# A change to a kernel

A Trainium2 kernel in Tile for eight cores. Each change is traced through the code before it is run; then its result is given, and at the end why.

## The inputs

From the reference program:

~~~python
kernel_name = 'mk_perceiver_d1_seqx_r2_0ef1a9'
~~~

The reference program's inputs, by name, type and shape, before any split over the cores:

~~~text
x: bfloat16 [1, 512, 512]
ctx_1024: bfloat16 [1, 8192, 512]
L0_xattn_Wq: bfloat16 [512, 512]
L0_xattn_bq: bfloat16 [512]
L0_xattn_Wk: bfloat16 [512, 512]
L0_xattn_bk: bfloat16 [512]
L0_xattn_Wv: bfloat16 [512, 512]
L0_xattn_bv: bfloat16 [512]
L0_xattn_We: bfloat16 [512, 512]
L0_xattn_be: bfloat16 [512]
L0_attn_W_qkva: bfloat16 [1536, 512]
L0_attn_gamma: bfloat16 [512]
L0_ffn_gate_w: bfloat16 [16, 512]
L0_ffn_w1: bfloat16 [16, 512, 512]
L0_ffn_w2: bfloat16 [16, 512, 512]
L0_ffn_shared_gu: bfloat16 [1024, 512]
L0_ffn_shared_down: bfloat16 [512, 512]
~~~

## The kernel

This version passes the check below. Parts that the changes do not touch are left out, as marked.

~~~python
import concourse.bass as bass
import concourse.tile as tile
from concourse import mybir
BF = mybir.dt.bfloat16
F32 = mybir.dt.float32
I32 = mybir.dt.int32
ACT = mybir.ActivationFunctionType
ALU = mybir.AluOpType
AX = mybir.AxisListType
GROUPS = [list(range(8))]
SCALE = 1.0 / (32.0 ** 0.5)
LN_EPS = 1e-5
BIG = 1e26
MAGIC = float(0x5F3759DF)
TINY = LN_EPS * 1e-24 / 512.0
def input_shard_spec():
    every = ("core_a", "core_b", "hbm")
    return {
        "ctx_1024": (None, every, None),
        "L0_ffn_w1": (every, None, None),
        "L0_ffn_w2": (every, None, None),
    }
def kernel(tc, ins, outs):
# ... lines 24 to 26 left out
    with tc.sbuf_pool(name="sb", bufs=1) as sb, \
            tc.psum_pool(name="ps", bufs=1, reuse_waits="tile") as psp, \
# ... lines 29 to 31 left out
        def T(shape, dt, name):
            key = (name, *shape)
            if key not in kept:
                kept[key] = sb.tile(shape, dt, name=name)
            return kept[key]
        names = [0]
        def bank(b, shape=(128, 512)):
            names[0] += 1
            return psp.tile(list(shape), F32, name=f"b{names[0]}", offset=b * 2048)
        ring = [7]
        turn = [0]
        def ps_tile():
            turn[0] += 1
            return bank(ring[turn[0] % len(ring)])
# ... lines 46 to 57 left out
        dnT = T([128, 4, 512], BF, "dnT")
        gwT = T([128, 4, 16], BF, "gwT")
        def wslice(key, lo, hi):
            return ins[key][:, lo:hi].rearrange("(k p) e -> p k e", p=128)
        def xload(c):
            nc.sync.dma_start(out=xt[c][:], in_=x[c * 256:(c + 1) * 256, :].rearrange("(q p) d -> p q d", p=128))
# ... lines 64 to 82 left out
        identb = T([128, 128], BF, "identb")
# ... lines 84 to 90 left out
        bq, be, gam = (bcol[:, 4 * i:4 * i + 4] for i in range(3))
# ... lines 92 to 103 left out
        sel = sel2[:, 0, 0:16]
        own = T([128, 16], BF, "own")
        nc.gpsimd.tensor_copy(own[:], identb[:, bass.ds(pid * 16, 16)])
        def make_sel():
            self32 = T([128, 16], F32, "self32")
            nc.vector.tensor_reduce(out=self32[:], in_=identb[:].rearrange("p (r a) -> p a r", a=16), axis=AX.X, op=ALU.add)
            nc.vector.tensor_copy(sel, self32[:])
            nc.vector.tensor_copy(sel2[:, 1, 16:32], self32[:])
        epsb = T([128, 1], F32, "epsb")
        nc.vector.memset(epsb[:], LN_EPS)
        def warm(n, t):
            for i in range(n):
                nc.tensor.matmul(t[:, 0:128], lhsT=ones[:], rhs=ones[:], start=True, stop=True)
        def bc(ap, n=4):
            return ap.unsqueeze(1).to_broadcast([128, n, ap.shape[-1]])
# ... lines 119 to 131 left out
        def biases(t):
            nc.tensor.matmul(t[:, 0:16], lhsT=braw[:], rhs=identb[0:16, 0:16], start=True, stop=True)
            nc.vector.tensor_copy(bcol[:], t[:, 0:16])
            nc.vector.tensor_copy(bvh[:], bcol[:, 12:16])
# ... lines 136 to 139 left out
        def x_stats(c, q):
            st = T([128, 2, 6], F32, f"bn{c}")
            nc.vector.bn_stats(out=st[:, q, :], in_=xt[c][:, q, :])
            nc.vector.bn_aggr(out=mv[c][:, q, :], in_=st[:, q, :])
        def x_rstd(c):
            nc.scalar.activation(rstd[c][:], mv[c][:, :, 1], ACT.Ln, bias=epsb[:])
            nc.scalar.activation(rstd[c][:], rstd[c][:], ACT.Exp, scale=-0.5)
        def x_norm(c):
            for q in range(2):
                nc.vector.tensor_scalar(out=xn0[c][:, q, :], in0=xt[c][:, q, :], scalar1=mv[c][:, q, 0:1],
                                        scalar2=rstd[c][:, q:q + 1], op0=ALU.subtract, op1=ALU.mult)
        def x_turn(c, half, t, eng="dve"):
            for i in range(2):
                m = 2 * half + i
                for q in range(2):
                    nc.tensor.matmul(t[:, i * 256 + q * 128:i * 256 + (q + 1) * 128], lhsT=xn0[c][:, q, m * 128:(m + 1) * 128],
                                     rhs=identb[:], start=(i == 0 and q == 0), stop=(i == 1 and q == 1))
            dst = xc[c][:, 2 * half:2 * half + 2, :].rearrange("p m t -> p (m t)")
            if eng == "act":
                nc.scalar.activation(dst, t, ACT.Identity)
            else:
                nc.vector.tensor_copy(dst, t)
        def q_proj(pairs, t):
            for i, (c, g) in enumerate(pairs):
                for k in range(4):
                    nc.tensor.matmul(t[:, i * 256:(i + 1) * 256], lhsT=wq[:, k, g * 128:(g + 1) * 128], rhs=xc[c][:, k, :],
                                     start=(i == 0 and k == 0), stop=(i == len(pairs) - 1 and k == 3))
            (c, g), n = pairs[0], len(pairs)
            nc.vector.tensor_scalar(out=qT[:, g, c:c + n, :].rearrange("p c t -> p (c t)"), in0=t[:, 0:n * 256],
                                    scalar1=bq[:, g:g + 1], scalar2=None, op0=ALU.add)
        def k_proj(g, h, t, eng="dve"):
            for k in range(4):
                nc.tensor.matmul(t, lhsT=wk[:, k, g * 128:(g + 1) * 128], rhs=ctxT[h][:, k, :], start=(k == 0), stop=(k == 3))
            dst = kT[:, g, h * 512:(h + 1) * 512]
            if eng == "act":
                nc.scalar.activation(dst, t, ACT.Identity)
            else:
                nc.vector.tensor_copy(dst, t)
        def v_proj(g, h, t):
            for i in range(4):
                for k in range(4):
                    nc.tensor.matmul(t[:, i * 128:(i + 1) * 128], lhsT=ctxT[h][:, k, i * 128:(i + 1) * 128],
                                     rhs=wv[:, k, g * 128:(g + 1) * 128], start=(i == 0 and k == 0), stop=(i == 3 and k == 3))
            nc.vector.tensor_copy(vaug[:, 4 * h:4 * h + 4, 4 * g:4 * g + 4, 0:32],
                                  t.rearrange("p (i h e) -> p i h e", i=4, h=4))
# ... lines 185 to 187 left out
        rw = [T([128, 2, 16], F32, f"rw_{c}") for c in range(2)]
        r4 = [[T([128, 512], BF, f"r4_{c}_{q}") for q in range(2)] for c in range(2)]
        r5 = [[T([128, 512], BF, f"r5_{c}_{q}") for q in range(2)] for c in range(2)]
        every = [t for c in range(2) for t in (*r1[c], r2[c], r3[c], rw[c], *r4[c], *r5[c])]
        def scores(i, c, g, ktp, safe=False):
            ts = [bank(2 * ((2 * i + pr) % 3), (128, 2, 2, 256)) for pr in range(2)]
            for kt in range(2):
                for pr in range(2):
                    for hh in range(2):
                        j = 2 * pr + hh
                        ko = (2 * ktp + kt) * 128
                        nc.tensor.matmul(ts[pr][:, hh, kt, :], lhsT=kT[32 * j:32 * j + 32, g, ko:ko + 128],
                                         rhs=qT[32 * j:32 * j + 32, g, c, :], start=not safe or kt == 0, stop=not safe)
            if safe:
                for j in range(4):
                    for kt in range(2):
                        nc.tensor.matmul(ts[j // 2][:, j % 2, kt, :], lhsT=pick[32 * j:32 * j + 32, 4 * g + j, :],
                                         rhs=mT[c][32 * j:32 * j + 32, :],
                                         start=False, stop=kt == 1)
            ps = []
            for pr in range(2):
                p = pp.tile([128, 2, 2, 256], BF, name="P")
                nc.scalar.activation(p[:], ts[pr][:], ACT.Exp, scale=SCALE)
                ps.append(p)
            return ps
        def av(g, ktp, pr, p, acc):
            for kt in range(2):
                for hh in range(2):
                    j = 2 * pr + hh
                    for qc in range(2):
                        first = ktp == 0 and pr == 0 and kt == 0 and hh == 0 and qc == 0
                        last = ktp == 3 and pr == 1 and kt == 1 and hh == 1 and qc == 1
                        nc.tensor.matmul(acc[:, qc, j, :], lhsT=p[:, hh, kt, qc * 128:(qc + 1) * 128],
                                         rhs=vaug[:, 2 * ktp + kt, 4 * g + j, :], start=first, stop=last)
        def finish_group(c, g, acc, cc, sems):
            ob = T([128, 2, 2, 128], BF, f"ob{c}_{g}")
            nc.vector.tensor_copy(ob[:, :, 0, :].rearrange("p q (h e) -> p q h e", e=32), acc[:, :, :, 0:32])
            dst = ob[:, :, 1, :].rearrange("p q (h e) -> p q h e", e=32)
            if g == 3:
                nc.vector.tensor_copy(dst, acc[:, :, :, 32:33].to_broadcast([128, 2, 4, 32]))
            else:
                sb4 = T([128, 2, 4, 1], BF, f"sb4_{c}_{g}")
                nc.vector.tensor_copy(sb4[:], acc[:, :, :, 32:33])
                nc.gpsimd.tensor_copy(dst, sb4[:].to_broadcast([128, 2, 4, 32]))
            inc = cc.remote_dma_broadcast_einops(
                r1[c][g][:].rearrange("p q v e -> p (q v e)"), ob[:].rearrange("p q v e -> p (q v e)"),
                remote_sem=sems[g], rearrange="R (S a) f -> S (R a) f")
            cc.wait_inc(sems[g], inc, acquire=[r1[c][g][:]])
        an = [T([128, 4, 32], BF, f"an{c}") for c in range(2)]
        u = [T([128, 4, 32], F32, f"u{c}") for c in range(2)]
        def merge(c, gs):
            n = len(gs)
            po = ps_tile()
            for i, g in enumerate(gs):
                r = r1[c][g]
                for v in range(2):
                    for q in range(2):
                        o = (v * n + i) * 32 + 16 * q
                        nc.tensor.matmul(po[:, o:o + 16], lhsT=r[:, q, v, :], rhs=sel,
                                         start=(i == 0 and q == 0 and v == 0), stop=(i == n - 1 and q == 1 and v == 1))
            w = n * 32
            rs = T([128, w], F32, f"rS{c}_{gs[0]}")
            sl = slice(gs[0], gs[-1] + 1)
            nc.vector.reciprocal(rs[:], po[:, w:2 * w])
            nc.vector.tensor_tensor(out=an[c][:, sl, :].rearrange("p g t -> p (g t)"), in0=po[:, 0:w], in1=rs[:], op=ALU.mult)
            nc.vector.tensor_tensor(out=u[c][:, sl, :].rearrange("p g t -> p (g t)"), in0=po[:, w:2 * w], in1=rs[:], op=ALU.max)
        xb = [T([128, 4, 2, 16], F32, f"xb{c}") for c in range(2)]
        xbc = [T([128, 4, 32], F32, f"xbc{c}") for c in range(2)]
        xbh = T([128, 4, 2, 32], BF, "xbh")
        wem = T([128, 4, 128], BF, "wem")
        def own_x(t):
            for m in range(4):
                for k in range(4):
                    nc.tensor.matmul(t[:, 256 + m:257 + m], lhsT=we[:, k, m * 128:(m + 1) * 128], rhs=bvh[:, k:k + 1],
                                     start=(m == 0 and k == 0), stop=False)
            for c in range(2):
                for m in range(4):
                    for q in range(2):
                        o = ((c * 4 + m) * 2 + q) * 16
                        nc.tensor.matmul(t[:, o:o + 16], lhsT=xt[c][:, q, m * 128:(m + 1) * 128], rhs=own[:],
                                         start=False, stop=(o == 240))
            nc.vector.tensor_tensor(out=be2[:], in0=t[:, 256:260], in1=be, op=ALU.add)
            for c in range(2):
                nc.vector.tensor_tensor(out=xb[c][:].rearrange("p m q a -> p m (q a)"),
                                        in0=t[:, c * 128:(c + 1) * 128].rearrange("p (m s) -> p m s", m=4),
                                        in1=be2[:].unsqueeze(2).to_broadcast([128, 4, 32]), op=ALU.add)
                nc.vector.tensor_copy(xbh[:, :, c, :], xb[c][:].rearrange("p m q a -> p m (q a)"))
        def centre_x(t):
            for m in range(4):
                nc.tensor.matmul(t[:, 0:64], lhsT=ones[:], rhs=xbh[:, m].rearrange("p c t -> p (c t)"), start=(m == 0), stop=(m == 3))
            for c in range(2):
                nc.vector.tensor_tensor(out=xbc[c][:], in0=xb[c][:].rearrange("p m q a -> p m (q a)"),
                                        in1=bc(t[:, c * 32:(c + 1) * 32]), op=ALU.subtract)
        def we_mean(g):
            s = T([128, 1], F32, f"wes{g}")
            nc.vector.tensor_reduce(out=s[:], in_=we[:, g, :], axis=AX.X, op=ALU.add)
            nc.vector.tensor_scalar(out=wem[:, g, :], in0=s[:].to_broadcast([128, 128]), scalar1=-1.0 / 512.0, scalar2=None,
                                    op0=ALU.mult)
        eps2 = {}
        for tag, val in (("a", TINY * 2.0 ** 42), ("f", LN_EPS)):
            eps2[tag] = T([128, 1], F32, "eps2" + tag)
            nc.vector.memset(eps2[tag][:], val)
        ln21 = T([128, 1], F32, "ln21")
        nc.vector.memset(ln21[:], 21.0 * 0.6931471805599453)
        def out_proj(c, gs, xp, first, last):
            for g in gs:
                for m in range(4):
                    wm = we[:, g, m * 128:(m + 1) * 128]
                    a = an[c][:, g, :]
                    nc.tensor.matmul(xp[:, m * 32:(m + 1) * 32], lhsT=wm, rhs=a, start=(first and g == gs[0] and m == 0), stop=False)
                    nc.tensor.matmul(xp[:, m * 32:(m + 1) * 32], lhsT=wem[:, g, :], rhs=a, start=False, stop=(last and m == 3 and g == gs[-1]))
        def out_plain(c, xq):
            for g in range(4):
                for m in range(4):
                    nc.tensor.matmul(xq[:, m * 32:(m + 1) * 32], lhsT=we[:, g, m * 128:(m + 1) * 128], rhs=an[c][:, g, :],
                                     start=(g == 0 and m == 0), stop=(g == 3 and m == 3))
        X = [{}, {}]
        def v3(ap):
            return ap.rearrange("p (m t) -> p m t", m=4)
        def inv_std(c, tag, st):
            rs = T([128, 32], F32, f"rs{tag}{c}")
            if c == 0 and tag == "a":
                v = T([128, 32], F32, f"v{tag}{c}")
                nc.vector.tensor_scalar(out=v[:], in0=st[:, 0:32], scalar1=0.0 if tag == "a" else LN_EPS, scalar2=TINY,
                                        op0=ALU.add, op1=ALU.max)
                rsqrt(rs[:], v[:], 32, f"{tag}{c}")
            else:
                up = 2.0 ** 42 if tag == "a" else 1.0
                nc.scalar.activation(rs[:], st[:, 0:32], ACT.Ln, scale=up, bias=eps2[tag][:])
                nc.scalar.activation(rs[:], rs[:], ACT.Exp, scale=-0.5, bias=ln21[:] if tag == "a" else 0.0)
            return rs
        def square_mean(c, tag, d):
            sq = T([128, 4, 32], BF, f"sq{tag}{c}")
            nc.vector.tensor_tensor(out=sq[:], in0=d[:], in1=d[:], op=ALU.mult)
            X[c]["sq" + tag] = sq
        def mean_mm(src):
            st = ps_tile()
            for m in range(4):
                nc.tensor.matmul(st[:, 0:32], lhsT=ones[:], rhs=src[:, m], start=(m == 0), stop=(m == 3))
            return st
        def s1_first(c, gs):
            X[c]["xp"] = ps_tile()
            out_proj(c, gs, X[c]["xp"], True, gs[-1] == 3)
        def s1_last(c):
            d = X[c]["d"] = T([128, 4, 32], F32, f"d{c}")
            nc.vector.tensor_tensor(out=d[:], in0=v3(X[c]["xp"][:, 0:128]), in1=xbc[c][:], op=ALU.add)
            square_mean(c, "a", d)
        def s2(c):
            d = X[c]["d"]
            st = mean_mm(X[c]["sqa"])
            rs = inv_std(c, "a", st)
            xn = X[c]["xn"] = T([128, 4, 32], BF, f"xn{c}")
            nc.vector.scalar_tensor_tensor(out=xn[:], in0=bc(rs[:]), scalar=TINY ** -0.5, in1=d[:], op0=ALU.min, op1=ALU.mult)
        def s2_x1(c):
            x1 = X[c]["x1"] = T([128, 4, 32], F32, f"x1_{c}")
            xq = ps_tile()
            out_plain(c, xq)
            nc.vector.tensor_tensor(out=x1[:], in0=v3(xq[:, 0:128]), in1=xb[c][:].rearrange("p m q a -> p m (q a)"), op=ALU.add)
        def s3(c, cc, sems):
            for _ in s3_parts(c, cc, sems):
                pass
        def s3_parts(c, cc, sems):
            xn = X[c]["xn"]
            if len(ring) > 2:
                ha, hv, hq = (ps_tile()[:, 0:128] for _ in range(3))
            else:
                hp = ps_tile()
                ha, hv, hq = (hp[:, i * 128:(i + 1) * 128] for i in range(3))
            for j, (h, e0) in enumerate(((ha, 8), (hv, 4), (hq, 0))):
                if j == 2 and c == 0:
                    yield
                for i in range(4):
                    for k in range(4):
                        lone = len(ring) > 2
                        nc.tensor.matmul(h[:, i * 32:(i + 1) * 32], lhsT=wqg[:, k, (e0 + i) * 128:(e0 + i + 1) * 128], rhs=xn[:, k, :],
                                         start=(i == 0 and k == 0 and (lone or j == 0)),
                                         stop=(i == 3 and k == 3 and (lone or j == 2)))
            tz = T([128, 4, 2, 16], F32, f"tz{c}")
            a, a0 = az[c], a0z[c]
# ... lines 367 to 369 left out
            tv = tz[:].rearrange("p m q t -> p (m q) t")
            nc.vector.tensor_scalar(out=a[:, :, 1:16], in0=tv[:, :, 1:16], scalar1=0.5, scalar2=0.5, op0=ALU.mult, op1=ALU.add)
            nc.vector.tensor_scalar(out=a0[:, :, 0:1], in0=tv[:, :, 0:1], scalar1=0.5, scalar2=0.5, op0=ALU.mult, op1=ALU.add)
            a2 = a[:].rearrange("p s t -> p (s t)")
            nc.vector.tensor_tensor_scan(out=yl, data0=a2, data1=hv,
                                         initial=0.0, op0=ALU.mult, op1=ALU.add)
            nc.vector.tensor_tensor_scan(out=pl, data0=a2, data1=a0[:].rearrange("p s t -> p (s t)"),
                                         initial=0.0, op0=ALU.mult, op1=ALU.add)
            cy = T([128, 16], F32, f"cy{c}")
            nc.vector.tensor_copy(cy[:], ypl[:].rearrange("p v (s t) -> p (v s) t", t=16)[:, :, 15])
            inc = cc.remote_dma_broadcast_einops(r2[c][:], cy[:], remote_sem=sems[4], repeat="R p f -> S p R f")
            cc.wait_inc(sems[4], inc, acquire=[r2[c][:]])
            X[c]["gate"] = pl, yl, hq
            if c == 0:
                s3_tail(c)
        def s3_tail(c):
            pl, yl, hq = X[c]["gate"]
            x1 = X[c]["x1"]
            nc.vector.tensor_tensor(out=yl, in0=yl, in1=hq, op=ALU.mult)
            nc.vector.tensor_tensor(out=pl, in0=pl, in1=hq, op=ALU.mult)
            nc.vector.tensor_tensor(out=yl, in0=yl, in1=x1[:].rearrange("p m t -> p (m t)"), op=ALU.add)
            X[c]["pl"], X[c]["yl"] = pl, yl
            if c == 1:
                nc.vector.tensor_copy(yaz[1][:, :, 0], carry[0][:, :, 16])
        def s4(c):
            pa, ya = paz[c], yaz[c]
            rr = r2[c][:].rearrange("p r (v m q) -> p v m q r", v=2, m=4, q=2)
            nc.vector.tensor_copy(pa[:, :, 1:17].rearrange("p m (q r) -> p m q r", q=2), rr[:, 0])
            nc.vector.tensor_copy(ya[:, :, 1:17].rearrange("p m (q r) -> p m q r", q=2), rr[:, 1])
            nc.vector.tensor_tensor_scan(out=carry[c][:].rearrange("p m s -> p (m s)"),
                                         data0=pa[:].rearrange("p m s -> p (m s)"),
                                         data1=ya[:].rearrange("p m s -> p (m s)"),
                                         initial=0.0, op0=ALU.mult, op1=ALU.add)
            x2 = X[c]["x2"] = T([128, 4, 32], F32, f"x2_{c}")
            mine = carry[c][:, :, 0:16].rearrange("p m (q r) -> p m q r", q=2)[:, :, :, bass.ds(pid, 1)]
            nc.vector.tensor_tensor(out=x2[:].rearrange("p m (q t) -> p m q t", q=2),
                                    in0=X[c]["pl"].rearrange("p (m q t) -> p m q t", m=4, q=2),
                                    in1=mine.to_broadcast([128, 4, 2, 16]), op=ALU.mult)
            yl = v3(X[c]["yl"])
            x2h = X[c]["x2h"] = T([128, 4, 32], BF, f"x2h{c}")
            nc.vector.tensor_tensor(out=x2h[:], in0=x2[:], in1=yl, op=ALU.add)
            nc.vector.tensor_tensor(out=x2[:], in0=x2[:], in1=yl, op=ALU.add)
        def s5(c, between=lambda: None):
            x2 = X[c]["x2"]
            mt = mean_mm(X[c]["x2h"])
            between()
            d3 = X[c]["d3"] = T([128, 4, 32], F32, f"d{c}")
            nc.vector.tensor_tensor(out=d3[:], in0=x2[:], in1=bc(mt[:, 0:32]), op=ALU.subtract)
            square_mean(c, "f", d3)
            x2l = X[c]["x2l"] = T([128, 4, 32], BF, f"x2l{c}")
            nc.gpsimd.tensor_tensor(out=x2l[:], in0=x2[:], in1=X[c]["x2h"][:], op=ALU.subtract)
        def s6(c, cc, sems, between=lambda: None):
            d3 = X[c]["d3"]
            st = mean_mm(X[c]["sqf"])
            between()
            rs = inv_std(c, "f", st)
            xf = X[c]["xf"] = T([128, 4, 32], F32, f"xf{c}")
            xh = X[c]["xh"] = T([128, 4, 32], BF, f"xh{c}")
            nc.vector.tensor_tensor(out=xh[:], in0=d3[:], in1=bc(rs[:]), op=ALU.mult)
            inc = cc.remote_dma_broadcast_einops(r3[c][:].rearrange("p r m t -> p r (m t)"), xh[:].rearrange("p m t -> p (m t)"),
                                                 remote_sem=sems[5], repeat="R p f -> S p R f")
            cc.wait_inc(sems[5], inc, acquire=[r3[c][:]])
            nc.vector.tensor_tensor(out=xf[:], in0=d3[:], in1=bc(rs[:]), op=ALU.mult)
        def s7_router(c):
            xf = X[c]["xf"]
            lg = ps_tile()
            for k in range(4):
                nc.tensor.matmul(lg[0:32, 0:16], lhsT=xf[:, k, :], rhs=gwf[:, k, :], start=(k == 0), stop=(k == 3))
            t8 = T([32, 8], F32, f"t8{c}")
            lgs = T([32, 16], F32, f"lgs{c}")
            nc.vector.tensor_copy(lgs[:], lg[0:32, 0:16])
            nc.vector.max(out=t8[:], in_=lgs[:])
            nm = T([32, 1], F32, f"nm{c}")
            nc.vector.tensor_scalar(out=nm[:], in0=t8[:, 0:1], scalar1=-1.0, scalar2=None, op0=ALU.mult)
            ex = T([32, 16], F32, f"ex{c}")
            X[c]["router"] = lgs, t8, nm, ex
        def s7_exp(c):
            lgs, t8, nm, ex = X[c]["router"]
            nc.scalar.activation(ex[:], lgs[:], ACT.Exp, bias=nm[:])
        def s7_weights(c, cc, sems):
            lgs, t8, nm, ex = X[c]["router"]
            wt = T([32, 16], F32, f"wt{c}")
            ws = T([32, 1], F32, f"ws{c}")
            nc.vector.scalar_tensor_tensor(out=wt[:], in0=lgs[:], scalar=t8[:, 3:4], in1=ex[:], op0=ALU.is_ge, op1=ALU.mult)
            nc.vector.tensor_reduce(out=ws[:], in_=wt[:], axis=AX.X, op=ALU.add)
            nc.vector.reciprocal(ws[:], ws[:])
            nc.vector.tensor_scalar(out=wt[:], in0=wt[:], scalar1=ws[:, 0:1], scalar2=None, op0=ALU.mult)
            inc = cc.remote_dma_broadcast_einops(rw[c][:], wt[:], remote_sem=sems[6], repeat="R (q a) f -> S (R a) q f",
                                                 sizes={"a": 16})
            cc.wait_inc(sems[6], inc, acquire=[rw[c][:]])
        def s7_shared(c):
            xh = X[c]["xh"]
            gp = ps_tile()
            for i in range(8):
                for k in range(4):
                    nc.tensor.matmul(gp[:, i * 32:(i + 1) * 32], lhsT=guT[:, k, i * 128:(i + 1) * 128], rhs=xh[:, k, :],
                                     start=(i == 0 and k == 0), stop=(i == 7 and k == 3))
            X[c]["gp"] = gp
        def s7_sh(c):
            gp = X[c]["gp"]
            sg = T([128, 128], F32, f"sg{c}")
            sh = X[c]["sh"] = T([128, 4, 32], BF, f"sh{c}")
            nc.scalar.activation(sg[:], gp[:, 0:128], ACT.Silu)
            nc.vector.tensor_tensor(out=sh[:].rearrange("p m t -> p (m t)"), in0=sg[:], in1=gp[:, 128:256], op=ALU.mult)
        def s8(c, n, t=None):
            e, i2 = divmod(n, 2)
            if n == 0:
                X[c]["hid"] = T([128, 2, 4, 256], BF, f"hid{c}")
            h = ps_tile() if t is None else t
            for i in range(2):
                for k in range(4):
                    io = (2 * i2 + i) * 128
                    nc.tensor.matmul(h[:, i * 256:(i + 1) * 256], lhsT=w1T[e][:, k, io:io + 128],
                                     rhs=r3[c][:, :, k, :].rearrange("p r (q a) -> p q r a", a=16),
                                     start=(i == 0 and k == 0), stop=(i == 1 and k == 3))
            X[c]["h", n] = h
        def s8_hid(c, n):
            e, i2 = divmod(n, 2)
            nc.scalar.activation(X[c]["hid"][:, e, 2 * i2:2 * i2 + 2].rearrange("p i t -> p (i t)"), X[c]["h", n][:], ACT.Silu)
        def s9_w(c):
            wmy = X[c]["wmy"] = T([128, 2, 2], F32, f"wmy{c}")
            nc.vector.tensor_copy(wmy[:], rw[c][:, :, bass.ds(pid * 2, 2)])
        def s9(c, q, e):
            hid = X[c]["hid"]
            o = X[c]["o", q, e] = ps_tile()
            for i in range(4):
                nc.tensor.matmul(o[:], lhsT=hid[:, e, i, 128 * q:128 * q + 128], rhs=w2T[e][:, i, :],
                                 start=(i == 0), stop=(i == 3))
        def s9_scale(c, q):
            o0 = X[c]["o0", q] = pp.tile([128, 512], F32, name="s")
            nc.scalar.activation(o0[:], X[c]["o", q, 0][:], ACT.Identity, scale=X[c]["wmy"][:, q, 0:1])
        def s9_send(c, q, cc, sems):
            pt = T([128, 512], BF, f"pt{c}_{q}")
            nc.vector.scalar_tensor_tensor(out=pt[:], in0=X[c]["o", q, 1][:], scalar=X[c]["wmy"][:, q, 1:2],
                                           in1=X[c]["o0", q][:], op0=ALU.mult, op1=ALU.add)
            inc = cc.remote_dma_broadcast_einops(r4[c][q][:], pt[:], remote_sem=sems[7 + q], rearrange="R (S a) f -> S (R a) f")
            cc.wait_inc(sems[7 + q], inc, acquire=[r4[c][q][:]])
        def s10x(c):
            fp = X[c]["fp"] = bank(6 + c)
            for m in range(4):
                for part in ("x2h", "x2l"):
                    nc.tensor.matmul(fp[0:32, m * 128:(m + 1) * 128], lhsT=X[c][part][:, m, :], rhs=identb[:],
                                     start=(m == 0 and part == "x2h"), stop=False)
        def s10d(c, ks=range(4)):
            fp = X[c]["fp"]
            for i in ks:
                nc.tensor.matmul(fp[0:32, :], lhsT=X[c]["sh"][:, i, :], rhs=dnT[:, i, :], start=False, stop=(i == 3))
            if 3 in ks:
                res = X[c]["res"] = T([32, 512], F32, f"res{c}")
                nc.scalar.activation(res[:], fp[0:32, :], ACT.Identity)
        def s11(c, q, cc, sems):
            fp = ps_tile()
            fo = T([32, 512], BF, f"fo{c}_{q}")
            nc.tensor.matmul(fp[0:32, :], lhsT=sel2[:, q, :], rhs=r4[c][q][:], start=True, stop=True)
            nc.vector.tensor_tensor(out=fo[:], in0=fp[0:32, :], in1=X[c]["res"][:], op=ALU.add)
            inc = cc.remote_dma_broadcast_einops(r5[c][q][:], fo[16 * q:16 * q + 16, :], remote_sem=sems[9 + q], repeat="R a f -> S (R a) f")
            cc.wait_inc(sems[9 + q], inc, acquire=[r5[c][q][:]])
            nc.sync.dma_start(out=out[0, c * 256 + q * 128:c * 256 + (q + 1) * 128, :], in_=r5[c][q][:])
        okb = [T([128, 128], BF, f"ok{c}") for c in range(2)]
        cnt = T([128, 1], F32, "cnt")
        rc = T([128, 8], F32, "rc")
        flag = T([128, 1], I32, "flag")
        def guard(c):
            nc.gpsimd.tensor_scalar(out=okb[c][:], in0=u[c][:].rearrange("p g t -> p (g t)"), scalar1=BIG, scalar2=None,
                                    op0=ALU.is_le)
        def guard_send(cc, sem):
            t = ps_tile()
            for c in range(2):
                nc.tensor.matmul(t[:, 0:128], lhsT=ones[:], rhs=okb[c][:], start=c == 0, stop=c == 1)
            junk = T([128, 128], F32, "junk")
            nc.scalar.activation(junk[:], t[:, 0:128], ACT.Identity, accum_out=cnt[:])
            inc = cc.remote_dma_broadcast_einops(rc[:].unsqueeze(2), cnt[:], remote_sem=sem, repeat="R p f -> S p R f")
            cc.wait_inc(sem, inc, acquire=[rc[:]])
        def guard_read():
            n = 8
            while n > 1:
                n //= 2
                nc.gpsimd.tensor_tensor(out=rc[:, 0:n], in0=rc[:, 0:n], in1=rc[:, n:2 * n], op=ALU.add)
            nc.gpsimd.tensor_scalar(out=flag[:], in0=rc[:, 0:1], scalar1=511.9, scalar2=None, op0=ALU.is_lt)
        def row_max(cc, sem):
            mx = T([128, 4, 16], F32, "mx")
# ... lines 551 to 553 left out
            for cq in range(4):
                c, qc = divmod(cq, 2)
                for hd in range(16):
                    g, j = divmod(hd, 4)
                    for h in range(2):
                        t = ps_tile()
                        nc.tensor.matmul(t[:], lhsT=qT[32 * j:32 * j + 32, g, c, qc * 128:(qc + 1) * 128],
                                         rhs=kT[32 * j:32 * j + 32, g, h * 512:(h + 1) * 512], start=True, stop=True)
                        nc.vector.tensor_reduce(out=m2[:, h:h + 1], in_=t[:], axis=AX.X, op=ALU.max)
                    nc.vector.tensor_tensor(out=mx[:, cq, hd:hd + 1], in0=m2[:, 0:1], in1=m2[:, 1:2], op=ALU.max)
            inc = cc.remote_dma_broadcast_einops(rm[:], mx[:].rearrange("p c h -> p (c h)"), remote_sem=sem,
                                                 repeat="R p f -> S p R f")
            cc.wait_inc(sem, inc, acquire=[rm[:]])
            nc.vector.tensor_reduce(out=gm[:], in_=rm[:].rearrange("p r f -> p f r"), axis=AX.X, op=ALU.max)
            g3 = gm[:].rearrange("p (c h) -> p c h", c=4)
# ... lines 569 to 591 left out
        steps = [(c, g, ktp) for c, g in order for ktp in range(4)]
        wt_ = bank(6)
        x_stats(0, 0)
        x_stats(0, 1)
# ... lines 596 to 598 left out
        x_stats(1, 1)
        warm(55, wt_)
        x_turn(0, 0, bank(0)[:])
        x_turn(0, 1, bank(1)[:], eng="act")
        x_rstd(1)
        biases(bank(2))
        k_proj(0, 0, bank(4)[:], eng="act")
        x_norm(1)
        q_proj([(0, 0)], bank(3))
        x_turn(1, 0, bank(5)[:])
        x_turn(1, 1, bank(4)[:])
        for k in range(4):
            nc.gpsimd.tensor_scalar(out=wqg[:, k, :], in0=wqg[:, k, :], scalar1=gam[:, k:k + 1], scalar2=None, op0=ALU.mult)
        nc.gpsimd.tensor_copy(gwf[:], gwT[:])
        with tc.collective(replica_groups=GROUPS, shared_outs=[t[:] for t in (rc, *every)], sems=23) as cc:
            sems = [cc.sems[0:11], cc.sems[11:22]]
            P = {}
            acc = {}
            def do_av(i, pr):
                c, g, ktp = steps[i]
                if (c, g) not in acc:
                    acc[c, g] = bank(6, (128, 2, 4, 33))
                av(g, ktp, pr, P[i][pr], acc[c, g])
                if ktp == 3 and pr == 1:
                    finish_group(c, g, acc[c, g], cc, sems[c])
            s0, s1 = sems
            gates = s3_parts(0, cc, s0)
            plan = [
                (50, lambda: merge(0, [0, 1, 2])),
                (53, lambda: merge(0, [3])),
                (54, lambda: (s1_first(0, [0, 1, 2, 3]), s1_last(0))),
                (55.5, lambda: s2(0)),
                (56, lambda: s2_x1(0)),
                (58, lambda: next(gates)),
                (59, lambda: next(gates, None)),
                (63, lambda: merge(1, [0, 1, 2])),
            ]
            dve = {18: make_sel, 19: lambda: we_mean(0), 20: lambda: we_mean(1), 21: lambda: we_mean(2), 22: lambda: we_mean(3)}
            n = len(steps)
            ring[:] = [6]
            def place(h):
                while plan and plan[0][0] <= h:
                    plan.pop(0)[1]()
            for i in range(n + 1):
                if i < n:
                    c, g, ktp = steps[i]
                    P[i] = scores(i, c, g, ktp)
                    place(2 * i - 0.5)
                if i >= 1:
                    do_av(i - 1, 0)
                turned = i >= 1 and steps[i - 1][2] == 3
                if turned:
                    do_av(i - 1, 1)
                if i == 3:
                    nc.scalar.preload_act_table_set("exp_and_others")
                if i in beside:
                    fn, *args = beside[i]
                    fn(*args, ps_tile()[:])
                else:
                    place(2 * i)
                if i == 0:
                    ring[:] = [7]
                if i >= 1 and not turned:
                    do_av(i - 1, 1)
                place(2 * i + 1)
                if i in dve:
                    dve[i]()
            assert not plan
            LN, SILU = "natural_log_exp_and_others", "silu_and_others"
            ring[:] = [0, 1, 2, 3, 4, 5]
            turn[0] = -1
            nc.scalar.preload_act_table_set(LN)
            s1_first(1, [0, 1, 2])
            s4(0)
            idle = bank(7)
            warm(12, idle)
            s5(0)
            warm(8, idle)
            s6(0, cc, s0, lambda: (merge(1, [3]), warm(10, idle)))
            out_proj(1, [3], X[1]["xp"], False, True)
            s1_last(1)
            s7_router(0)
            s7_shared(0)
            s7_exp(0)
            guard(0)
            s2(1)
            s7_weights(0, cc, s0)
            nc.scalar.preload_act_table_set(SILU)
            s10x(0)
            s3(1, cc, s1)
            s7_sh(0)
            s8(0, 0)
            s8_hid(0, 0)
            s2_x1(1)
            s8(0, 1)
            s8_hid(0, 1)
            s8(0, 2)
            s8_hid(0, 2)
            nc.scalar.preload_act_table_set(LN)
            guard(1)
            s3_tail(1)
            s9_w(0)
            s8(0, 3, bank(7))
            s4(1)
            s5(1, lambda: s9(0, 0, 0))
            s6(1, cc, s1, lambda: s9(0, 1, 0))
            s9_scale(0, 0)
            s9_scale(0, 1)
            s7_router(1)
            s10d(0)
            s7_shared(1)
            s7_exp(1)
            nc.scalar.preload_act_table_set(SILU)
            s8_hid(0, 3)
            s7_sh(1)
            s7_weights(1, cc, s1)
            guard_send(cc, cc.sems[22])
            s10x(1)
            s8(1, 0)
            s8_hid(1, 0)
            s9(0, 0, 1)
            s9_send(0, 0, cc, s0)
            s9(0, 1, 1)
            s9_send(0, 1, cc, s0)
            guard_read()
            s8(1, 1)
            s8_hid(1, 1)
            s11(0, 0, cc, s0)
            s8(1, 2)
            s8_hid(1, 2)
            s8(1, 3)
            s8_hid(1, 3)
            s9_w(1)
            s9(1, 0, 0)
            s9_scale(1, 0)
            s11(0, 1, cc, s0)
            s9(1, 1, 0)
            s9_scale(1, 1)
            s9(1, 0, 1)
            s9_send(1, 0, cc, s1)
            s10d(1)
            s9(1, 1, 1)
            s9_send(1, 1, cc, s1)
            s11(1, 0, cc, s1)
            s11(1, 1, cc, s1)
        redo = nc.values_load(flag[0:1, 0:1], min_val=0, max_val=1, skip_runtime_bounds_check_because="a comparison's result")
        with tc.If(redo > 0):
            with tc.collective(replica_groups=GROUPS, shared_outs=[t[:] for t in (rm, *every)], sems=23) as cc:
                sems = [cc.sems[0:11], cc.sems[11:22]]
                ring[:] = [7]
                row_max(cc, cc.sems[22])
                for c in range(2):
                    sm = sems[c]
                    X[c] = {}
                    for g in range(4):
                        ac = bank(6, (128, 2, 4, 33))
                        for ktp in range(4):
                            ps = scores(ktp, c, g, ktp, safe=True)
                            for pr in range(2):
                                av(g, ktp, pr, ps[pr], ac)
                        finish_group(c, g, ac, cc, sm)
                    ring[:] = [0, 1, 2, 3, 4, 5]
                    merge(c, [0, 1, 2, 3])
                    s1_first(c, [0, 1, 2, 3])
                    s1_last(c)
                    s2(c)
                    s2_x1(c)
                    s3(c, cc, sm)
                    if c == 1:
                        s3_tail(c)
                    s4(c)
                    s5(c)
                    s6(c, cc, sm)
                    s7_shared(c)
                    s7_sh(c)
                    s7_router(c)
                    s7_exp(c)
                    s7_weights(c, cc, sm)
                    s9_w(c)
                    for n in range(4):
                        s8(c, n)
                        s8_hid(c, n)
                    for q in range(2):
                        for e in range(2):
                            s9(c, q, e)
                        s9_scale(c, q)
                        s9_send(c, q, cc, sm)
                    s10x(c)
                    s10d(c)
                    for q in range(2):
                        s11(c, q, cc, sm)
                    ring[:] = [7]
~~~

## The check

Each version is built for the chip and then run in the instruction-level simulator with its race detector on. The run must end, and the outputs must be finite and agree with the reference within bounds. A version can fail by a data race, a semaphore race, a deadlock, NaN or inf, wrong values, a read of memory that it has not written, or a refusal by the build. The simulator fills memory that was never written with NaN and refuses most reads of bytes that still belong to an earlier tile. Tile gives a tile its slot at its first write; tiles of one tag take their slots in the order in which the code first writes them, while other ready work may be reordered; a deadlock over slots is found when the kernel is built. The race detector takes semaphore waits and drains, with what follows from them, as order. Queue order serves between TensorE's matmuls and transposes, except in the row-tile case below; on another engine it does not order a compute instruction's write after an earlier compute instruction's read, whatever the distance. It also counts as data races, when nothing orders them, two engines on one PSUM bank and 32-partition quadrant, reads included; two matmuls from different row tiles of one tiling mode into one bank and quadrant; and two Pool instructions in which different Q7 cores both read or both write the same 16 partitions, the cores being counted from each operand's start partition. A wait on an engine's compute instruction covers its earlier compute instructions. Most reads of SBUF or PSUM bytes last written under another tensor's name are refused, padding included.

## Change 1, to the kernel above

~~~diff
--- before.py
+++ after.py
@@ -223,7 +223,9 @@
             ob = T([128, 2, 2, 128], BF, f"ob{c}_{g}")
             nc.vector.tensor_copy(ob[:, :, 0, :].rearrange("p q (h e) -> p q h e", e=32), acc[:, :, :, 0:32])
             dst = ob[:, :, 1, :].rearrange("p q (h e) -> p q h e", e=32)
-            if g == 3:
+            if g == 3 and c == 1:
+                nc.scalar.activation(dst, acc[:, :, :, 32:33].to_broadcast([128, 2, 4, 32]), ACT.Identity)
+            elif g == 3:
                 nc.vector.tensor_copy(dst, acc[:, :, :, 32:33].to_broadcast([128, 2, 4, 32]))
             else:
                 sb4 = T([128, 2, 4, 1], BF, f"sb4_{c}_{g}")
@@ -235,7 +237,8 @@
             cc.wait_inc(sems[g], inc, acquire=[r1[c][g][:]])
         an = [T([128, 4, 32], BF, f"an{c}") for c in range(2)]
         u = [T([128, 4, 32], F32, f"u{c}") for c in range(2)]
-        def merge(c, gs):
+        X = [{}, {}]
+        def merge(c, gs, split=False):
             n = len(gs)
             po = ps_tile()
             for i, g in enumerate(gs):
@@ -248,6 +251,11 @@
             w = n * 32
             rs = T([128, w], F32, f"rS{c}_{gs[0]}")
             sl = slice(gs[0], gs[-1] + 1)
+            X[c]["po", gs[0]] = po, rs, w, sl
+            if not split:
+                merge_rows(c, gs[0])
+        def merge_rows(c, g0):
+            po, rs, w, sl = X[c]["po", g0]
             nc.vector.reciprocal(rs[:], po[:, w:2 * w])
             nc.vector.tensor_tensor(out=an[c][:, sl, :].rearrange("p g t -> p (g t)"), in0=po[:, 0:w], in1=rs[:], op=ALU.mult)
             nc.vector.tensor_tensor(out=u[c][:, sl, :].rearrange("p g t -> p (g t)"), in0=po[:, w:2 * w], in1=rs[:], op=ALU.max)
@@ -301,7 +309,6 @@
                 for m in range(4):
                     nc.tensor.matmul(xq[:, m * 32:(m + 1) * 32], lhsT=we[:, g, m * 128:(m + 1) * 128], rhs=an[c][:, g, :],
                                      start=(g == 0 and m == 0), stop=(g == 3 and m == 3))
-        X = [{}, {}]
         def v3(ap):
             return ap.rearrange("p (m t) -> p m t", m=4)
         def inv_std(c, tag, st):
@@ -416,8 +423,6 @@
             d3 = X[c]["d3"] = T([128, 4, 32], F32, f"d{c}")
             nc.vector.tensor_tensor(out=d3[:], in0=x2[:], in1=bc(mt[:, 0:32]), op=ALU.subtract)
             square_mean(c, "f", d3)
-            x2l = X[c]["x2l"] = T([128, 4, 32], BF, f"x2l{c}")
-            nc.gpsimd.tensor_tensor(out=x2l[:], in0=x2[:], in1=X[c]["x2h"][:], op=ALU.subtract)
         def s6(c, cc, sems, between=lambda: None):
             d3 = X[c]["d3"]
             st = mean_mm(X[c]["sqf"])
@@ -504,25 +509,47 @@
                                            in1=X[c]["o0", q][:], op0=ALU.mult, op1=ALU.add)
             inc = cc.remote_dma_broadcast_einops(r4[c][q][:], pt[:], remote_sem=sems[7 + q], rearrange="R (S a) f -> S (R a) f")
             cc.wait_inc(sems[7 + q], inc, acquire=[r4[c][q][:]])
-        def s10x(c):
-            fp = X[c]["fp"] = bank(6 + c)
+        def s10(c):
+            dp = ps_tile()
             for m in range(4):
-                for part in ("x2h", "x2l"):
-                    nc.tensor.matmul(fp[0:32, m * 128:(m + 1) * 128], lhsT=X[c][part][:, m, :], rhs=identb[:],
-                                     start=(m == 0 and part == "x2h"), stop=False)
-        def s10d(c, ks=range(4)):
-            fp = X[c]["fp"]
-            for i in ks:
-                nc.tensor.matmul(fp[0:32, :], lhsT=X[c]["sh"][:, i, :], rhs=dnT[:, i, :], start=False, stop=(i == 3))
-            if 3 in ks:
-                res = X[c]["res"] = T([32, 512], F32, f"res{c}")
-                nc.scalar.activation(res[:], fp[0:32, :], ACT.Identity)
+                for i in range(4):
+                    nc.tensor.matmul(dp[:, m * 32:(m + 1) * 32], lhsT=dnT[:, i, m * 128:(m + 1) * 128], rhs=X[c]["sh"][:, i, :],
+                                     start=(m == 0 and i == 0), stop=(m == 3 and i == 3))
+            x3 = X[c]["x2"]
+            nc.vector.tensor_tensor(out=x3[:], in0=x3[:], in1=v3(dp[:, 0:128]), op=ALU.add)
+            hi = X[c]["hi"] = T([128, 4, 32], BF, f"hi{c}")
+            lo = X[c]["lo"] = T([128, 4, 32], BF, f"lo{c}")
+            nc.gpsimd.tensor_copy(hi[:], x3[:])
+            nc.gpsimd.tensor_tensor(out=lo[:], in0=x3[:], in1=hi[:], op=ALU.subtract)
+        def s10_turn(c, t, toks, last):
+            n = len(toks)
+            for m in range(4):
+                for part in ("hi", "lo"):
+                    nc.tensor.matmul(t[0:n, m * 128:(m + 1) * 128], lhsT=X[c][part][:, m, toks[0]:toks[0] + n], rhs=identb[:],
+                                     start=(m == 0 and part == "hi"), stop=last and m == 3 and part == "lo")
+        def s10_res(c):
+            t = ps_tile()
+            s10_turn(c, t, range(32), True)
+            res = X[c]["res"] = T([32, 512], F32, f"res{c}")
+            nc.scalar.activation(res[:], t[0:32, :], ACT.Identity)
+        def s11_ready(c, q):
+            t = X[c]["fp", q] = ps_tile()
+            s10_turn(c, t, range(16 * q, 16 * q + 16), False)
+        def s11_sum(c, q, cc, sems):
+            t = X[c]["fp", q]
+            fo = T([16, 512], BF, f"fs{c}_{q}")
+            nc.tensor.matmul(t[0:16, :], lhsT=sel, rhs=r4[c][q][:], start=False, stop=True)
+            nc.vector.tensor_copy(fo[:, 0:256], t[0:16, 0:256])
+            nc.scalar.activation(fo[:, 256:512], t[0:16, 256:512], ACT.Identity)
+            s11_out(c, q, fo[:], cc, sems)
         def s11(c, q, cc, sems):
             fp = ps_tile()
             fo = T([32, 512], BF, f"fo{c}_{q}")
             nc.tensor.matmul(fp[0:32, :], lhsT=sel2[:, q, :], rhs=r4[c][q][:], start=True, stop=True)
             nc.vector.tensor_tensor(out=fo[:], in0=fp[0:32, :], in1=X[c]["res"][:], op=ALU.add)
-            inc = cc.remote_dma_broadcast_einops(r5[c][q][:], fo[16 * q:16 * q + 16, :], remote_sem=sems[9 + q], repeat="R a f -> S (R a) f")
+            s11_out(c, q, fo[16 * q:16 * q + 16, :], cc, sems)
+        def s11_out(c, q, fo, cc, sems):
+            inc = cc.remote_dma_broadcast_einops(r5[c][q][:], fo, remote_sem=sems[9 + q], repeat="R a f -> S (R a) f")
             cc.wait_inc(sems[9 + q], inc, acquire=[r5[c][q][:]])
             nc.sync.dma_start(out=out[0, c * 256 + q * 128:c * 256 + (q + 1) * 128, :], in_=r5[c][q][:])
         okb = [T([128, 128], BF, f"ok{c}") for c in range(2)]
@@ -631,7 +658,8 @@
                 (56, lambda: s2_x1(0)),
                 (58, lambda: next(gates)),
                 (59, lambda: next(gates, None)),
-                (63, lambda: merge(1, [0, 1, 2])),
+                (63, lambda: merge(1, [0, 1, 2], split=True)),
+                (64, lambda: s4(0)),
             ]
             dve = {18: make_sel, 19: lambda: we_mean(0), 20: lambda: we_mean(1), 21: lambda: we_mean(2), 22: lambda: we_mean(3)}
             n = len(steps)
@@ -667,45 +695,45 @@
             LN, SILU = "natural_log_exp_and_others", "silu_and_others"
             ring[:] = [0, 1, 2, 3, 4, 5]
             turn[0] = -1
+            idle = bank(5)
+            ring[:] = [0, 1, 2, 3, 4]
             nc.scalar.preload_act_table_set(LN)
-            s1_first(1, [0, 1, 2])
-            s4(0)
-            idle = bank(7)
-            warm(12, idle)
             s5(0)
+            merge_rows(1, 0)
             warm(8, idle)
-            s6(0, cc, s0, lambda: (merge(1, [3]), warm(10, idle)))
+            s6(0, cc, s0, lambda: s1_first(1, [0, 1, 2]))
+            s7_router(0)
+            merge(1, [3])
+            s7_exp(0)
+            s7_shared(0)
             out_proj(1, [3], X[1]["xp"], False, True)
+            ring[:] = [0, 1, 2, 3, 4, 5]
             s1_last(1)
-            s7_router(0)
-            s7_shared(0)
-            s7_exp(0)
+            s7_weights(0, cc, s0)
             guard(0)
             s2(1)
-            s7_weights(0, cc, s0)
             nc.scalar.preload_act_table_set(SILU)
-            s10x(0)
+            s8(0, 0)
             s3(1, cc, s1)
             s7_sh(0)
-            s8(0, 0)
             s8_hid(0, 0)
-            s2_x1(1)
             s8(0, 1)
             s8_hid(0, 1)
+            s2_x1(1)
             s8(0, 2)
             s8_hid(0, 2)
             nc.scalar.preload_act_table_set(LN)
             guard(1)
             s3_tail(1)
             s9_w(0)
-            s8(0, 3, bank(7))
+            s9(0, 0, 0)
             s4(1)
-            s5(1, lambda: s9(0, 0, 0))
+            s5(1, lambda: s8(0, 3, bank(7)))
             s6(1, cc, s1, lambda: s9(0, 1, 0))
             s9_scale(0, 0)
             s9_scale(0, 1)
+            s10(0)
             s7_router(1)
-            s10d(0)
             s7_shared(1)
             s7_exp(1)
             nc.scalar.preload_act_table_set(SILU)
@@ -713,7 +741,7 @@
             s7_sh(1)
             s7_weights(1, cc, s1)
             guard_send(cc, cc.sems[22])
-            s10x(1)
+            s10_res(0)
             s8(1, 0)
             s8_hid(1, 0)
             s9(0, 0, 1)
@@ -736,11 +764,13 @@
             s9_scale(1, 1)
             s9(1, 0, 1)
             s9_send(1, 0, cc, s1)
-            s10d(1)
+            s10(1)
             s9(1, 1, 1)
             s9_send(1, 1, cc, s1)
-            s11(1, 0, cc, s1)
-            s11(1, 1, cc, s1)
+            s11_ready(1, 0)
+            s11_ready(1, 1)
+            s11_sum(1, 0, cc, s1)
+            s11_sum(1, 1, cc, s1)
         redo = nc.values_load(flag[0:1, 0:1], min_val=0, max_val=1, skip_runtime_bounds_check_because="a comparison's result")
         with tc.If(redo > 0):
             with tc.collective(replica_groups=GROUPS, shared_outs=[t[:] for t in (rm, *every)], sems=23) as cc:
@@ -783,8 +813,8 @@
                             s9(c, q, e)
                         s9_scale(c, q)
                         s9_send(c, q, cc, sm)
-                    s10x(c)
-                    s10d(c)
+                    s10(c)
+                    s10_res(c)
                     for q in range(2):
                         s11(c, q, cc, sm)
                     ring[:] = [7]
~~~

### Trace

1. The hunks in order:
   - `finish_group`: for g == 3, c == 1 the denominators go to `ob` by a ScalarE Identity reading `acc` (bank 6).
   - `X` moves up. `merge` is split into matmuls and `merge_rows`, with `po, rs, w, sl` kept in `X[c]["po", g0]`.
   - `s5` loses `x2l`. `s10x`/`s10d` become `s10`, `s10_turn`, `s10_res`, `s11_ready`, `s11_sum` and `s11_out`, with new SBUF names `hi`, `lo`, `fs`.
   - The plan gets `split=True` at 63 and `s4(0)` at 64.
   - The tail: `idle = bank(5)`, the ring cut to [0..4] and later restored to [0..5], and calls reordered. `s8(0, 3, bank(7))` keeps bank 7 but moves into `s5(1, ...)`.
   - The redo branch uses `s10`, `s10_res`.

2. ScalarE in `finish_group`: the input is fp32 PSUM with a zero step, the output bf16 SBUF, and both views are [128, 2, 4, 32]. The Trainium skill's PSUM page lets ScalarE read PSUM. VectorE reads the same bank just before, and Tile orders a same-bank pair of engines within one tensor. The two writes to `ob` cover different v halves, and the send reads `ob` after both. Identity is a cheap function found in every table set. This closes.

3. Does `X` exist when `merge` runs, and does `X[c]["po", 0]` survive? `X = [{}, {}]` now stands before `merge`; the redo branch resets `X[c]` before its own `merge`. Both dictionaries are filled before use.

4. Split merge: at i = 31, `place(63)` runs `merge(1, [0,1,2], split=True)`, with ring [7], so `po` is bank 7. At i = 32, `turned` holds, `do_av(31, 1)` and `finish_group(1, 3)` come first, then `place(64)` runs `s4(0)`, which takes no PSUM. `merge_rows(1, 0)` follows `s5(0)`. Does anything write bank 7 between? `idle` is now bank 5, and the ring has no 7. The next use is `s8(0, 3, bank(7))`, much later. `assert not plan` is satisfied, since 64 <= 2*32.

5. `s4(0)` at 64 reads `r2[0]`, received under `s3_parts(0)` at 59, and `X[0]["pl"]` from `s3_tail(0)`, run in that same step. Producers precede it.

6. The tail ring by hand. `turn[0] = -1`, and `ps_tile` increments before it indexes. With ring [0,1,2,3,4]:
   - `s5(0)`: turn 0, bank 0 (`mt`), read inside `s5`.
   - `s6(0)`: turn 1, bank 1 (`st`).
   - `s1_first(1, [0,1,2])`: turn 2, bank 2 (`xp`), open until `s1_last(1)`.
   - `s7_router(0)`: turn 3, bank 3 (`lg`).
   - `merge(1, [3])`: turn 4, bank 4.
   - `s7_shared(0)`: turn 5, 5 % 5 = 0, so `gp` is bank 0.

   `mt` in bank 0 was last read in `s5(0)`, so `gp` gets the bank.

7. Then `ring[:] = [0, 1, 2, 3, 4, 5]`, with `turn` left at 5. `s1_last(1)` takes none; `s7_weights` and `guard` take none. `s2(1)` calls `mean_mm`: turn 6, 6 % 6 = 0, so `st` is bank 0 again. Is `gp` finished with? Its readers are in `s7_sh(0)`: `nc.scalar.activation(sg[:], gp[:, 0:128], ACT.Silu)` and the VectorE product with `gp[:, 128:256]`. `s7_sh(0)` is written after `s2(1)`, the SILU preload, `s8(0, 0)` and `s3(1, cc, s1)`. So two consecutive allocations name bank 0, and the first still has readers ahead.

8. What does `st` wait for? Its first matmul needs `gp`'s release, which depends on all of `gp`'s accessors, the Silu among them. The Silu stands on ScalarE behind `inv_std(1, "a", st)`: c == 1 takes the else branch, so `nc.scalar.activation(rs[:], st[:, 0:32], ACT.Ln, ...)` and an Exp come first, then `nc.scalar.preload_act_table_set(SILU)`. The Ln reads `st`. The chain is: `st` matmul, waiting on the release of `gp`, on Silu, on the ScalarE order, on Ln, on the `st` matmul. The Trainium skill's PSUM page calls the ScalarE queue strict FIFO, so no hardware reordering undoes it.

9. Could the scheduler hoist the Silu, which is ready once `gp`'s matmuls are done? Ready work may be reordered. But the preload of SILU stands between the LN-set functions and Silu, and moving Silu over it would cost its meaning. VectorE holds the same shape: `xn` of `s2(1)` and the scans of `s3(1)` stand before the product reading `gp`. The printed lines do not rule the hoist out, so this stays a strong suspicion of a cycle rather than a proof.

10. Did the earlier version have such a pair? There `gp(0)` was turn 5, bank 5, with a constant ring of 6; `s2(1)` took bank 0, `s3(1)` 1 to 3, `s8(0,0)` bank 4, and bank 5 returned only in `s2_x1(1)`, after `s7_sh(0)`. The overlap is new and comes from changing the modulus between turns 5 and 6.

11. The rest of the ring: `s8(0,0)` bank 1; `s3(1)` 2, 3, 4; `s8(0,1)` 5; `s2_x1(1)` 0; `s8(0,2)` 1; `s9(0,0,0)` 2, after `s3_tail(1)` read `hq` in 4; `mt` 3; `st` 4; `s9(0,1,0)` 5; `s10(0)` 0; router 1; `gp(1)` 2; guard 3; `s10_res(0)` 4; `s8(1,0)` 5. Later, `s11_ready` takes 0 and 1 (turns 36, 37), whose readers are earlier. No other live tile is overtaken.

12. New tail arithmetic: `s10` adds dn*sh into `x2` with the transposed layout, `lhsT=dnT[:, i, m block]` giving [128 features, 32 tokens]. `hi`/`lo` are written on Pool over the same partitions per core. `s10_turn` starts the bank once, then `sel` (16 columns) adds on 16 rows with bits set. `fs` halves are disjoint columns. Removal of `x2l` leaves no reader. Values hold.

13. Weighing: the one fault found is bank 0 given to `st` while `gp` still has unread readers behind `st`'s own consumers. The forecast is a deadlock over slots, found at the build. A pass remains possible only if the scheduler carries the Silu and its product ahead of `s2(1)`.

Verdict before the run: it deadlocks (chance of passing: 13 in 100).

### Result

The version deadlocked.

~~~text
concourse.bass_interp.DeadlockException: Deadlock detected!
Tile b116_1992 (needed by I-1993, InstMatmult from kernel.py::333) is waiting for a slot of tag 'offset=0 bytes=2048 bufs=1 align_bytes=32' of pool 'ps' (bufs=1); all of that tag's slots are held by b115_1938.
If the tiles on a line above must be live at the same time, raise bufs= for their tag or give some of them another tag.
If tiles on the same bytes must be live at the same time, give one of them other bytes, for example with offset= or a larger ring window.
Core 0, ins I-1994, InstMatmult from kernel.py::333 deadlocked waiting for instruction I-1993, InstMatmult from kernel.py::333 to start in instruction I-1994
Core 0, ins I-1995, InstMatmult from kernel.py::333 deadlocked waiting for instruction I-1994, InstMatmult from kernel.py::333 to start in instruction I-1995
Core 0, ins I-1998, InstActivation from kernel.py::323 deadlocked waiting for instruction I-1996, InstMatmult from kernel.py::333 to complete in instruction I-1998
Core 0, ins I-1999, InstActivation from kernel.py::324 deadlocked waiting for instruction I-1998, InstActivation from kernel.py::323 to complete in instruction I-1999
Core 0, ins I-2001, InstTensorScalarPtr from kernel.py::347 deadlocked waiting for instruction I-1999, InstActivation from kernel.py::324 to complete in instruction I-2001
Core 0, ins I-2002, InstLoadActFuncSet from kernel.py::715 deadlocked waiting for instruction I-1999, InstActivation from kernel.py::324 to start in instruction I-2002
Core 0, ins I-2005, InstMatmult from kernel.py::487 deadlocked waiting for instruction I-1996, InstMatmult from kernel.py::333 to start in instruction I-2005
Core 0, ins I-2006, InstMatmult from kernel.py::487 deadlocked waiting for instruction I-2005, InstMatmult from kernel.py::487 to start in instruction I-2006
Core 0, ins I-2007, InstMatmult from kernel.py::487 deadlocked waiting for instruction I-
~~~

## Trying a fix

Steps 6 to 8 hold: `b115_1938` is `gp` of `s7_shared(0)`, `b116_1992` is `st` of `s2(1)`, both at offset 0. The Ln and Exp are I-1998 and I-1999, the preload I-2002. Restoring the ring before `s7_shared(0)` gives `gp` bank 5 and moves no other tile.

~~~diff
--- before.py
+++ after.py
@@ -706,7 +706,7 @@
             merge(1, [3])
             s7_exp(0)
+            ring[:] = [0, 1, 2, 3, 4, 5]
             s7_shared(0)
             out_proj(1, [3], X[1]["xp"], False, True)
-            ring[:] = [0, 1, 2, 3, 4, 5]
             s1_last(1)
             s7_weights(0, cc, s0)
~~~

At turn 5 `gp` takes bank 5, whose `idle` tile has only the earlier warm matmuls. Bank 5 returns at turn 11 in `s8(0, 1)`, written after `s7_sh(0)` reads `gp`. `st` takes bank 0 after `mt` is read. Later turns keep their banks, and a recount through turn 37 finds each predecessor's readers written first. The remaining risk is a race or wrong value in the new tail, hidden by the build failure; it looks small. Chance of passing: 88 in 100.

The patched version passed the check.

The pass confirms that the cycle over bank 0 is gone and that no second fault met the check; the patched version was not run on a chip. The patch cures the fault for the check and moves only the ring's restore point, ahead of two calls, of which only `s7_shared(0)` draws a bank. In exchange, `s8(0, 1)` must now wait for the readers of `gp` in bank 5. The forecast's recount of readers guessed at left-out lines for `ha` in `s3_parts`.

## Why change 1 failed

The message shows the deciding wait: a second tile of a `bufs=1` tag waits until the first is released. A release depends on all the tile's readers. Here the Silu that reads `gp` stands behind the SILU load, which waits for the Exp and Ln of `s2(1)`, and the Ln reads `st`, the second tile, so neither could go first. Before the change a ring of constant length kept six consecutive draws on six banks, and a bank came back only after its readers were written. For the ring's draws, all of one size, each `bank` number is such a tag, so two lengths under one running `turn` broke that spacing.

On a chip. The build stops while the instructions are being ordered, so no program exists and nothing reaches a chip.

The trace in hindsight. Steps 6 to 8 decided it. The counts in steps 6, 10 and 11 recompute, through turns 36 and 37.

The doubt in step 9, whether the Silu could be hoisted over the SILU load, is settled: the message has the load waiting for the Exp and bank 0 still held, so no hoist freed it.

Step 4 rested on the left-out `beside` table for bank 7 in the last trip, and step 5 on `s3_parts`, partly left out. The patched version keeps those parts as they were and passed.

To carry over. When a round-robin bank ring changes length while its counter keeps running, recompute each index across the switch. Where a bank returns before the readers of its previous tile are written, check that nothing which must run ahead of those readers, table loads and activations included, needs the new tile.
